# A change to a kernel

A Trainium2 kernel in raw Bass. Each change is traced through the code before it is run; then its result is given, and at the end why.

## The inputs

From the reference program:

~~~python
kernel_name = 'mk_macaron_d1_jaxref_r8_90f061'
~~~

The reference program's inputs, by name, type and shape:

~~~text
L0_attn_x: float32 [8, 1024, 128]
L0_attn_W_in: float32 [128, 772]
L0_attn_conv_w: float32 [512, 4]
L0_attn_conv_b: float32 [512]
L0_attn_dt_bias: float32 [4]
L0_attn_A_log: float32 [4]
L0_attn_D: float32 [4]
L0_attn_norm_w: float32 [256]
L0_attn_W_out: float32 [256, 128]
L0_ffn_router_w: float32 [8, 128]
L0_ffn_w_gate: float32 [8, 128, 256]
L0_ffn_w_up: float32 [8, 128, 256]
L0_ffn_w_down: float32 [8, 256, 128]
~~~

## The kernel

This version passes the check below. Parts that the changes do not touch are left out, as marked.

~~~python
import concourse.bass as bass
from concourse import mybir
from contextlib import ExitStack
P = 128
D = 128
BATCH, SEQ = 8, 1024
N = BATCH * SEQ
TILES = N // P
E = 8
H = 256
WROW = 4 * H + 4 * D
DOWN = 4 * H
LN_EPS = 1e-5
INNER = 2 * D
HEADS, HD = 4, 64
STATE = 128
CONV = INNER + 2 * STATE
CH = CONV // P
CONV_K = 4
ZW = INNER + HEADS
CT = SEQ // P
# ... lines 22 to 30 left out
AX = mybir.AxisListType
ds = bass.ds
class Group:
    def __init__(self, index, first, tiles, pair, x_home, y_home):
        self.index, self.first, self.tiles, self.pair = index, first, tiles, pair
        self.x_home, self.y_home = x_home, y_home
        self.end = first + tiles
        self.pairs = tiles + SPARE
        self.pair_end = pair + self.pairs
def groups_of(sizes, x_homes, y_homes):
    out, first, pair = [], 0, 0
    for i, (n, x_home, y_home) in enumerate(zip(sizes, x_homes, y_homes)):
        out.append(Group(i, first, n, pair, x_home, y_home))
        first, pair = out[-1].end, out[-1].pair_end
# ... lines 45 to 47 left out
LAYER1 = groups_of((8, 8, 12, 16, 20), (0, 1, 2, 0, 1), (0, 1, 2, 3, 4))
LAYER2 = groups_of((24, 16, 16, 8), (3, 1, 2, 0), (4, 1, 2, 0))
PAIRS1, PAIRS2 = LAYER1[-1].pair_end, LAYER2[-1].pair_end
MOST = max(Y_HOMES)
SOON = 2 * SEQ // P
class Chain:
    def __init__(self, eng, sem, base=0):
        self.eng, self.sem, self.base, self.n = eng, sem, base, 0
    def __call__(self, ins):
        ins.then_inc(self.sem, 1)
        self.n += 1
        self.eng.wait_ge(self.sem, self.base + self.n)
def bc(ap, shape):
    return ap.broadcast_to(shape)
def need(eng, sem, count):
    if count > 0:
        eng.wait_ge(sem, count)
def build(nc, io, out):
    ctx = ExitStack()
    with ctx:
        def sb(name, shape, dt=fp32):
            return ctx.enter_context(nc.sbuf_tensor(name, shape, dt))
        def sem(name):
            return ctx.enter_context(nc.semaphore(name))
        b_x = ctx.enter_context(nc.psum_tensor("bank0", [P, 512], fp32))
        b_r = ctx.enter_context(nc.psum_tensor("bank1", [P, 512], fp32))
# ... lines 74 to 77 left out
        x_sb = sb("x_sb", [P, TILES, D])
# ... lines 79 to 83 left out
        after = sb("after", [P, P])
# ... lines 85 to 103 left out
        xd_dram = [nc.dram_tensor(f"x_dispatched{h}", ((2 * (n + SPARE) - 1) * P, D), fp32, kind="Internal").ap()
# ... lines 105 to 107 left out
        def rsqrt(c, r, v, tmp):
            c(nc.vector.tensor_scalar(r.bitcast(i32), v.bitcast(i32), -0.5, float(0x5F3759DF), ALU.mult, ALU.add))
            for _ in range(3):
                c(nc.vector.tensor_tensor(tmp, r, r, ALU.mult))
                c(nc.vector.scalar_tensor_tensor(out=tmp, in0=tmp, scalar=-0.5, in1=v, op0=ALU.mult, op1=ALU.mult))
                c(nc.vector.scalar_tensor_tensor(out=r, in0=tmp, scalar=1.5, in1=r, op0=ALU.add, op1=ALU.mult))
        class Norms:
# ... lines 115 to 119 left out
            def __init__(self):
                self.st = sb("ln_stats", [P, CT, 6])
                self.mv = sb("ln_moments", [P, CT, 2])
                self.var = sb("ln_var", [P, CT])
                self.tmp = sb("ln_newton", [P, CT])
                self.rstd = sb("ln_rstd", [P, CT])
                self.shift = sb("ln_shift", [P, CT])
                self.more = sb("ln_rstd_and_one", [P, CT])
# ... lines 128 to 140 left out
            def act(self, act, b, h, rstd=None, shift=None):
                rstd = self.rstd[:] if rstd is None else rstd
                shift = self.shift[:] if shift is None else shift
                for c in range(4 * h, 4 * h + 4):
                    last = nc.scalar.activation(xn_sb[:, CT * b + c, :], x_sb[:, CT * b + c, :], ACT.Identity,
                                                bias=shift[:, c:c + 1], scale=rstd[:, c:c + 1])
                last.then_inc(self.s_done, 1)
            def plus(self, act, b, h, more=None, shift=None):
                more = self.more[:] if more is None else more
                shift = self.shift[:] if shift is None else shift
# ... lines 151 to 155 left out
        norms = Norms()
        class MixerWeights:
            STEPS = CONV_K + 2
            def __init__(self, tb):
                self.w_in = tb("w_in", [D, ZW + CONV])
                self.cw = tb("conv_w_rows", [D, CONV_K, CONV])
                self.scaled = tb("w_scaled", [D, CONV])
                self.norm_w = tb("norm_w", [P, 2])
                self.s_in = sem("mixer_weights_in")
                self.s_a = sem("mixer_a_exp")
                self.s_al = sem("mixer_a_clamped")
                self.s_chain = sem("mixer_weights_chain")
# ... lines 168 to 197 left out
        class Setup:
            FILLS = [(0, 0, 23), (1, 0, 23), (2, 0, 31), (0, 23, 39), (1, 23, 47), (3, 0, 55), (2, 31, 39)]
            def __init__(self):
# ... lines 201 to 209 left out
            def load_x(self, sp, b):
                sp.dma_start(x_sb[:, CT * b:CT * b + CT, :],
                             io["x"][b * SEQ:(b + 1) * SEQ, :].rearrange("(t p) d -> p t d", p=P)).then_inc(self.s_x[b], 16)
# ... lines 213 to 218 left out
            def fill(self, eng, part):
                home, first, end = self.FILLS[part]
                eng.wait_ge(self.s_zero, 1)
                at = first * P
                for n, r in (((end - first) // 4 * 4, 4), ((end - first) % 4, (end - first) % 4)):
                    if n:
                        to = xd_dram[home][at:at + n * P, :].rearrange("(j p r) d -> p j (r d)", p=P, r=r)
                        eng.dma_start(to, bc(zeros[:, 0:r * D].unsqueeze(1), list(to.shape))).then_inc(self.s_fill[part], 16)
                        at += n * P
            def wait_filled(self, eng, part):
                _, first, end = self.FILLS[part]
# ... lines 230 to 269 left out
        row = [sb("row1", [P, TILES], i32), sb("row2", [P, TILES], i32)]
        expert_of = sb("expert_of", [P, 2 * max(PAIRS1, PAIRS2)], i32)
        class Apart:
            def __init__(self):
                self.s_cleared = sem("cleared")
                self.n = 0
# ... lines 276 to 280 left out
        class Combine:
# ... lines 282 to 284 left out
            def __init__(self, tb, layer, groups):
                self.shift = TILES * layer
                self.rows = [yd_dram[g.y_home][0:(2 * g.pairs - 1) * P, :] for g in groups for _ in range(g.tiles)]
                self.y_in = [[tb(f"y_in{i}{k}", [P, D]) for k in range(2)] for i in range(4)]
# ... lines 289 to 302 left out
            def dve(self, dve, t):
# ... lines 304 to 309 left out
                nc.vector.scalar_tensor_tensor(out=x_sb[:, t, :], in0=y[1][:], scalar=gate[:, 1, t:t + 1],
                                               in1=x_sb[:, t, :], op0=ALU.mult, op1=ALU.add).then_inc(self.s_both, 1)
        class Router:
            def __init__(self, tag, tb, groups):
# ... lines 314 to 338 left out
                self.s_ms = sem(f"{tag}_moments")
# ... lines 340 to 343 left out
                self.s_lread = sem(f"{tag}_logits_read")
# ... lines 345 to 348 left out
                self.s_cread = sem(f"{tag}_counts_read")
                self.s_row = sem(f"{tag}_rows_known")
                self.s_tab = sem(f"{tag}_experts_known")
                self.s_gt = sem(f"{tag}_sigmoid")
                self.s_sent = [sem(f"{tag}_rows_sent{i}") for i in range(4)]
                self.chained = 0
            def stats(self, dve, c, tiles, first):
# ... lines 356 to 372 stand in the diff
            def normed(self, act, k, first, rstd, shift):
                for t in (2 * k, 2 * k + 1):
                    j = t - first
                    last = nc.scalar.activation(xn_sb[:, t, :], x_sb[:, t, :], ACT.Identity,
                                                bias=shift[:, j:j + 1], scale=rstd[:, j:j + 1])
                last.then_inc(self.s_xn, 1)
            def turn(self, pe, k, ps, reused):
                pe.wait_ge(self.s_xn, k + 1)
                need(pe, self.s_xT, k - reused + 1)
                for j in range(2):
                    last = pe.transpose(ps[:, j * P:(j + 1) * P], xn_sb[:, 2 * k + j, :], ident[:])
                last.then_inc(self.s_tr, 1)
            def xT_copy(self, act, k, ps):
                need(act, self.s_lg, k - 3)
                act.wait_ge(self.s_tr, k + 1)
                nc.scalar.activation(self.xT[k % 4][:], ps, ACT.Copy).then_inc(self.s_xT, 1)
            def logits(self, pe, k, ps, taken):
                need(pe, self.s_lread, taken)
                pe.wait_ge(self.s_xT, k + 1)
                for j in range(2):
                    last = pe.matmul(ps[:, j * E:(j + 1) * E], self.xT[k % 4][:, j * P:(j + 1) * P], rw_sb[:],
                                     start=True, stop=True)
                last.then_inc(self.s_lg, 1)
            def take(self, dve, first, n, group_first, ps, taken):
                dve.wait_ge(self.s_lg, (first + n) // 2)
                j = first - group_first
# ... lines 399 to 413 stand in the diff
                    c(nc.vector.scalar_tensor_tensor(out=logit, in0=self.sel[:, 0, 0:n, :], scalar=-3e38,
                                                     in1=logit, op0=ALU.mult, op1=ALU.add))
            def select(self, dve, c, g):
                n = g.tiles
                need(dve, self.s_cnt, g.index)
                nc.vector.tensor_tensor(self.selb[:, 0:n, :], self.sel[:, 0, 0:n, :], self.sel[:, 1, 0:n, :], ALU.add
                                        ).then_inc(self.s_selb, 1)
                dve.wait_ge(self.s_selb, g.index + 1)
                c(nc.vector.tensor_reduce(self.base[:], self.selb[:, 0:n, :].rearrange("p t e -> p e t"), AX.X, ALU.add))
                nc.vector.tensor_copy(self.tsum[:], self.base[:]).then_inc(self.s_ts, 1)
            def counts(self, pe, g, ps, ps_total):
                n = g.tiles
                pe.wait_ge(self.s_selb, g.index + 1)
                need(pe, self.s_cread, g.index)
                s = self.selb
                pe.matmul(ps, before_bf[:], s[:, 0:n, :].rearrange("p t e -> p (t e)"), start=True, stop=False)
                for j in range(n - 1):
                    pe.matmul(ps[:, (j + 1) * E:].rearrange("p (t e) -> p t e", e=E), ones_bf[:],
# ... lines 432 to 441 stand in the diff
                ns = [P, E, n]
                c(nc.vector.tensor_tensor(self.cmp8t[:, :, 0:n], bc(self.count[:].unsqueeze(2), ns),
# ... lines 444 to 465 stand in the diff
                cmp = self.cmpslot[:, 0:m, :]
                c(nc.vector.tensor_tensor(cmp, bc(tile_no[:, 0:m].unsqueeze(2), ns), bc(self.first[:].unsqueeze(1), ns), ALU.is_ge))
                c(nc.vector.tensor_reduce(self.slotf[:, 0:m], cmp, AX.X, ALU.add))
                nc.vector.tensor_scalar(expert_of[:, 2 * g.pair:2 * g.pair_end], self.slotf[:, 0:m], -1.0, None, ALU.add
                                        ).then_inc(self.s_tab, 1)
            def sigmoid(self, act):
                act.wait_ge(self.s_selb, len(self.groups))
# ... lines 473 to 481 left out
            def scatter(self, pool, g, t, apart=False):
                if t == g.first:
                    pool.wait_ge(self.s_row, g.index + 1)
# ... lines 485 to 492 left out
            def scatter_paced(self, pool, ex, g, t, pair):
                if pair >= 0:
                    pool.wait_ge(ex.s_gu, pair + 1)
                self.scatter(pool, g, t, g.first > 0)
            def wait_sent(self, eng, tiles):
# ... lines 498 to 505 stand in the diff
                self.xr = first_rows.xr if first_rows else [tb(f"xr{i}", [P, 2, D]) for i in range(XB)]
                self.xh = [tb(f"xh{i}", [D, 2 * P], f32r) for i in range(3)]
                self.xl = [tb(f"xl{i}", [D, 2 * P], f32r) for i in range(3)]
# ... lines 509 to 515 left out
                self.s_xr = first_rows.s_xr if first_rows else [sem(f"{tag}_rows_in{i}") for i in range(XB)]
# ... lines 517 to 532 left out
            def rows(self, home, i):
                at = 2 * (i - self.group[i].pair) * P
                return home[at:at + self.live(i) * P, :].rearrange("(j p) d -> p j d", p=P)
            def load(self, sp, i):
# ... lines 537 to 539 left out
                if i == self.group[i].pair:
                    self.router.wait_sent(sp, self.group[i].end)
                sp.dma_start(self.xr[i % XB][:, 0:self.live(i), :], self.rows(xd_dram[self.group[i].x_home], i)).then_inc(self.s_xr[i % XB], 16)
            def store(self, sp, i):
                sp.wait_ge(self.s_y, i + 1)
                need(sp, self.s_yo[i % 2], 16 * (i // 2))
                sp.dma_start(self.rows(yd_dram[self.group[i].y_home], i), self.yr[i % 2][:, 0:self.live(i), :]).then_inc(self.s_yo[i % 2], 16)
# ... lines 547 to 549 left out
            def registers(self, pe, i):
                g = self.group[i]
                if (i - g.pair) % 4 == 0:
                    pe.wait_ge(self.router.s_tab, g.index + 1)
# ... lines 554 to 559 left out
            def weights(self, i, u):
                return w_res[:, ds(self.offsets[2 * i + u], 1), :].rearrange("p e f -> p (e f)")
            def out_bank(self, i):
# ... lines 563 to 569 stand in the diff
                need(pe, self.s_xl, i)
                for u in range(self.live(i)):
                    last = pe.transpose(b_x[:, u * P:(u + 1) * P], self.xr[i % XB][:, u, :], ident[:])
                last.then_inc(self.s_tr, 1)
# ... lines 574 to 593 left out
            def down(self, pe, i):
                pe.wait_ge(self.s_hl, i + 1)
                self.out_bank_free(pe, i)
                for u in range(self.live(i)):
                    w = self.weights(i, u)
                    to = self.out_bank(i)[:, u * 2 * D:(u + 1) * 2 * D]
                    for c in range(2):
                        at = DOWN + c * 2 * D
# ... lines 602 to 685 left out
        class FirstRows:
            def __init__(self, tb, g):
                self.g = g
                self.xr = [tb(f"xr{i}", [P, 2, D]) for i in range(XB)]
                self.s_xr = [sem(f"e2_rows_in{i}") for i in range(XB)]
            def load(self, sp, router):
                router.wait_sent(sp, self.g.end)
                for i in range(XB):
                    rows = xd_dram[self.g.x_home][2 * i * P:2 * (i + 1) * P, :].rearrange("(j p) d -> p j d", p=P)
                    sp.dma_start(self.xr[i][:], rows).then_inc(self.s_xr[i], 16)
        class LastRows:
            def __init__(self, tb):
# ... lines 698 to 719 stand in the diff
        def mixer(tmp, r, s_w2, setup, first_rows, kept):
            def tb(name, shape, dt=fp32):
                return tmp.enter_context(nc.sbuf_tensor(name, shape, dt))
# ... lines 723 to 729 left out
            e1 = tb("softplus_e", [P, CT, HEADS])
# ... lines 731 to 743 left out
            junk = tb("squares", [P, INNER])
            junk2 = tb("squares2", [P, D])
            yT = tb("yT", [P, INNER])
# ... lines 747 to 753 stand in the diff
            stmp = tb("state_decayed", [STATE, HEADS, HD])
            b_acc, b_z, b_seg, b_g, b_tok, b_y, b_up = banks[0:2], banks[2], banks[3], banks[4], banks[5], banks[6], banks[7]
            s_tr = sem("m_turned")
# ... lines 757 to 790 left out
            groups = [(k, h) for h in range(2) for k in range(CH)]
# ... lines 792 to 795 left out
            STATS, MOMENTS, NORM, TURN, LOGITS, CHOOSE, COUNTS = (6, 7), 9, 10, 11, 13, 14, 15
# ... lines 797 to 799 left out
            SEND = [CT * g.end // CT + COUNTS + 1 for g in LAYER2[0:2]]
# ... lines 801 to 805 left out
            def sends(t):
                for g in LAYER2[0:2]:
                    at = g.first + 2 * (t - SEND[g.index])
# ... lines 809 to 812 left out
            with nc.Block(no_gpsimd_drain=True) as block:
# ... lines 814 to 853 left out
                def _(pe):
                    def turn(b):
                        for h in range(2):
                            pe.wait_ge(norms.s_done, 2 * b + h + 1)
                            if b or h:
                                pe.wait_ge(s_ce, 8 * b)
                            for j in range(4):
                                last = pe.transpose(b_acc[h][:, j * P:(j + 1) * P], xn_sb[:, CT * b + 4 * h + j, :], ident[:])
                            last.then_inc(s_tr, 1)
                    def conv(b, g, first_tap=0, last_tap=CONV_K - 1):
# ... lines 864 to 870 left out
                        for tap in range(first_tap, last_tap + 1):
                            at = 1 + tap + 512 * h
# ... lines 873 to 877 left out
                    def zdt(b, c):
# ... lines 879 to 881 left out
                        at = 4 + P * c
# ... lines 883 to 896 left out
                    def front(t):
# ... lines 898 to 906 left out
                        if c == 0:
                            every = da[b % 2][:].rearrange("p c h -> p (c h)")
                            at, n = INNER + STATE, CT * HEADS
# ... lines 910 to 1144 left out
                def _(dve):
                    ch = Chain(dve, norms.s_chain, norms.chained)
                    rc = Chain(dve, r.s_ch)
# ... lines 1148 to 1227 left out
                    def factors(b):
# ... lines 1229 to 1251 left out
                        if b < B:
                            nc.vector.scalar_tensor_tensor(out=shift2[:, 0:high - CT], in0=mv2[:, 0:high - CT, 0], scalar=-1.0,
                                                           in1=rstd3[:, CT:high], op0=ALU.mult, op1=ALU.mult).then_inc(s_fac, 1)
                    def finish_rows(b):
                        dve.wait_ge(norms.s_plus, 2 * b + 2)
# ... lines 1257 to 1272 left out
                    for t in range(TILES):
# ... lines 1274 to 1289 left out
                        for q in range(ROUTED):
                            for n in range(2):
                                if since(t, q, STATS[n]) == 0:
                                    at = CT * q + 4 * n
                                    r.stats(dve, rc, range(at, at + 4), CT * q)
                            if since(t, q, LOGITS) == 0:
                                r.take(dve, CT * q, CT, GROUP_OF[q].first, b_g[:, 0:CT * E], q)
                            if since(t, q, CHOOSE) == 0 and q in LAST_OF:
                                for k in range(2):
                                    r.choose(dve, rc, LAST_OF[q], k)
# ... lines 1300 to 1307 stand in the diff
        R_LG, R_TOT = 2 * P, 2 * P + MOST * E
        b_rx = b_r[:, 0:2 * P]
# ... lines 1310 to 1384 stand in the diff
                @block.sync
                def _(sp):
                    setup.load_x(sp, 0)
                    sp.dma_start(rw_sb[:], io["router_wT"]).then_inc(setup.s_rw, 16)
                    setup.load_x(sp, 1)
                    setup.fill(sp, 0)
                    setup.load_x(sp, 2)
                    setup.load_x(sp, 3)
# ... lines 1393 to 1398 stand in the diff
                        if i >= LAG:
                            ex.store(sp, i - LAG)
                    sp.wait_ge(setup.s_wst, 16 * E)
                    ex.wait_stored(sp, PAIRS1)
                @block.gpsimd
                def _(pool):
                    setup.pool(pool)
# ... lines 1406 to 1412 stand in the diff
                        pool.wait_ge(ex.s_gu, BACK + t + 1)
                        combine.pool(pool, t, True)
                @block.tensor
                def _(pe):
                    pe.wait_ge(setup.s_const, 1)
                    pe.wait_ge(setup.s_rw, 16)
                    for g in LAYER1[0:2]:
                        for k in granules(g):
                            r.turn(pe, k, prologue_bank(k), 4)
# ... lines 1422 to 1429 stand in the diff
                        for s in beside:
# ... lines 1431 to 1456 stand in the diff
                            mixer_weights.load(act)
                        if i - BACK - 6 - CT in (0, 2):
                            act.wait_ge(norms.s_factors, 1)
# ... lines 1460 to 1462 left out
                def _(dve):
                    c = Chain(dve, r.s_ch)
                    ln_chain = Chain(dve, norms.s_chain)
                    def loaded(g):
                        for b in range(g.first // CT, (g.end + CT - 1) // CT):
                            dve.wait_ge(setup.s_x[b], 16)
                    def choose(g):
                        r.take(dve, g.first, g.tiles, g.first, b_r[:, R_LG:R_LG + g.tiles * E], g.index)
                        for k in range(2):
# ... lines 1472 to 1479 stand in the diff
                        r.stats(dve, c, range(g.first, g.end), g.first)
                        r.moments(dve, c, g.first, g.tiles)
                    dve.wait_ge(setup.s_const, 1)
# ... lines 1483 to 1485 left out
                    r.stats(dve, c, range(LAYER1[2].first, LAYER1[2].end), LAYER1[2].first)
                    r.moments(dve, c, LAYER1[2].first, LAYER1[2].tiles)
                    choose(LAYER1[1])
# ... lines 1489 to 1495 stand in the diff
                        for n in (1, 2):
                            g = LAYER1[2 + n]
                            if i in STATS[n]:
                                if i == STATS[n][0]:
                                    loaded(g)
                                at = g.first + 4 * (i - STATS[n][0])
# ... lines 1502 to 1518 left out
                    norms.chained = ln_chain.n
                    mixer_weights.dve_end(dve)
        def last_stage(tmp, r, s_w2, setup, first_rows, last_rows):
# ... lines 1522 to 1538 stand in the diff
                for t in range(g.first, g.end):
                    FETCH.append(max(g.pair_end + SETTLED, FETCH[-1] + 1 if FETCH else ALL_SENT))
            with nc.Block(no_gpsimd_drain=True) as block:
                @block.sync
                def _(sp):
# ... lines 1544 to 1548 left out
                    for b in range(BATCH):
                        combine.wait_done(sp, CT * (b + 1))
                        sp.dma_start(out[b * SEQ:(b + 1) * SEQ, :].rearrange("(t p) d -> p t d", p=P),
                                     x_sb[:, CT * b:CT * b + CT, :]).then_inc(s_out, 16)
                    sp.wait_ge(s_out, 16 * BATCH)
                @block.gpsimd
                def _(pool):
                    setup.wait_filled(pool, 6)
# ... lines 1557 to 1559 left out
                    for g in LAYER2:
                        ex.wait_stored(pool, g.pair_end)
                        for t in range(g.first, g.end):
                            if FETCH[t] < PAIRS2:
                                pool.wait_ge(ex.s_gu, FETCH[t] + 1)
                            combine.pool(pool, t, FETCH[t] < PAIRS2)
                @block.tensor
                def _(pe):
                    for i in range(-2, PAIRS2 + 2):
                        if i == 0:
                            pe.wait_ge(ex.s_w, 16 * E)
# ... lines 1571 to 1578 left out
                            s.act(act, i)
                        if i == SIGMOID:
                            r.sigmoid(act)
# ... lines 1582 to 1597 stand in the diff
                            combine.dve(dve, FETCH.index(i - LANDING))
                    for t in range(TILES):
                        if FETCH[t] + LANDING > PAIRS2 + 1:
                            combine.dve(dve, t)
        setup = Setup()
# ... lines 1603 to 1605 left out
        with ExitStack() as tmp:
            r2 = Router("r2", lambda name, shape, dt=fp32: tmp.enter_context(nc.sbuf_tensor(f"r2_{name}", shape, dt)), LAYER2)
            s_w2 = sem("e2_weights_loaded")
            def kept(name, shape, dt=fp32):
                return tmp.enter_context(nc.sbuf_tensor(f"kept_{name}", shape, dt))
            first_rows = FirstRows(kept, LAYER2[0])
            last_rows = LastRows(kept)
# ... lines 1613 to 1636 left out
~~~

## The check

Each version is built for the chip and then run in the instruction-level simulator with its race detector on. The run must end, and the outputs must be finite and agree with the reference within bounds. A version can fail by a data race, a semaphore race, a deadlock, NaN or inf, wrong values, a read of memory that it has not written, or a refusal by the build. The simulator fills memory that was never written with NaN and refuses most reads of bytes that still belong to an earlier tile. The race detector takes semaphore waits and drains, with what follows from them, as order. Queue order serves between TensorE's matmuls and transposes, except in the row-tile case below; on another engine it does not order a compute instruction's write after an earlier compute instruction's read, whatever the distance. It also counts as data races, when nothing orders them, two engines on one PSUM bank and 32-partition quadrant, reads included; two matmuls from different row tiles of one tiling mode into one bank and quadrant; and two Pool instructions in which different Q7 cores both read or both write the same 16 partitions, the cores being counted from each operand's start partition. A wait on an engine's compute instruction covers its earlier compute instructions. Most reads of SBUF or PSUM bytes last written under another tensor's name are refused, padding included.

## Change 1, to the kernel above

~~~diff
--- before.py
+++ after.py
@@ -356,17 +356,18 @@
                 for t in tiles:
                     last = nc.vector.bn_stats(self.st[:, t - first, :], x_sb[:, t, :])
                 c(last)
-            def moments(self, dve, c, first, n):
-                for j in range(n):
+            def moments(self, dve, c, first, n, at=0):
+                s = slice(at, at + n)
+                for j in range(at, at + n):
                     last = nc.vector.bn_aggr(self.mv[:, j, :], self.st[:, j, :])
                 c(last)
-                self.factors(dve, c, first, n)
-            def factors(self, dve, c, first, n):
-                c(nc.vector.tensor_scalar(self.var[:, 0:n], self.mv[:, 0:n, 1], LN_EPS, None, ALU.add))
+                c(nc.vector.tensor_scalar(self.var[:, s], self.mv[:, s, 1], LN_EPS, None, ALU.add))
                 need(dve, self.s_xn, first // 2)
-                rsqrt(c, self.rstd[:, 0:n], self.var[:, 0:n], self.newton[:, 0:n])
-                nc.vector.scalar_tensor_tensor(out=self.shift[:, 0:n], in0=self.mv[:, 0:n, 0], scalar=-1.0,
-                                               in1=self.rstd[:, 0:n], op0=ALU.mult, op1=ALU.mult).then_inc(self.s_ms, 1)
+                rsqrt(c, self.rstd[:, s], self.var[:, s], self.newton[:, s])
+                self.shifts(dve, s)
+            def shifts(self, dve, s):
+                nc.vector.scalar_tensor_tensor(out=self.shift[:, s], in0=self.mv[:, s, 0], scalar=-1.0,
+                                               in1=self.rstd[:, s], op0=ALU.mult, op1=ALU.mult).then_inc(self.s_ms, 1)
             def norm(self, act, k, part, first):
                 act.wait_ge(self.s_ms, part + 1)
                 self.normed(act, k, first, self.rstd[:], self.shift[:])
@@ -399,15 +400,22 @@
                 nc.vector.tensor_copy(self.logit[:, j:j + n, :], ps.rearrange("p (j e) -> p j e", e=E)
                                       ).then_inc(self.s_lread, 1)
                 dve.wait_ge(self.s_lread, taken + 1)
-            def choose(self, dve, c, g, k):
+            def best_of(self, dve, c, g, k):
                 n = g.tiles
                 tiles = slice(g.first, g.end)
                 full = [P, n, E]
-                logit, work, work2 = self.logit[:, 0:n, :], self.work[:, 0:n, :], self.work2[:, 0:n]
+                logit, work = self.logit[:, 0:n, :], self.work[:, 0:n, :]
                 best = self.best[:, k, tiles]
                 c(nc.vector.tensor_reduce(best, logit, AX.X, ALU.max))
                 c(nc.vector.tensor_tensor(work, logit, bc(best.unsqueeze(2), full), ALU.is_equal))
                 c(nc.vector.tensor_tensor(work, work, bc(rank8[:].unsqueeze(1), full), ALU.mult))
+            def choose(self, dve, c, g, k):
+                self.best_of(dve, c, g, k)
+                self.pick(dve, c, g, k)
+            def pick(self, dve, c, g, k):
+                n = g.tiles
+                full = [P, n, E]
+                logit, work, work2 = self.logit[:, 0:n, :], self.work[:, 0:n, :], self.work2[:, 0:n]
                 c(nc.vector.tensor_reduce(work2, work, AX.X, ALU.max))
                 c(nc.vector.tensor_tensor(self.sel[:, k, 0:n, :], work, bc(work2.unsqueeze(2), full), ALU.is_equal))
                 if k == 0:
@@ -432,10 +440,8 @@
                               bc(s[:, j:j + 1, :], [P, n - 1 - j, E]), start=False, stop=(j == n - 2))
                 pe.wait_ge(self.s_ts, g.index + 1)
                 pe.matmul(ps_total, ones_bf[:], self.tsum[:], start=True, stop=True).then_inc(self.s_cnt, 1)
-            def bases(self, dve, c, g, ps, ps_total):
+            def needs(self, dve, c, g, ps_total):
                 n = g.tiles
-                full = [P, n, E]
-                at = self.at[:, 0:n, :]
                 dve.wait_ge(self.s_ts, g.index + 1)
                 dve.wait_ge(self.s_cnt, g.index + 1)
                 c(nc.vector.tensor_copy(self.count[:], ps_total))
@@ -444,22 +450,26 @@
                                           bc(thresh[:, 0:n].unsqueeze(1), ns), ALU.is_gt))
                 c(nc.vector.tensor_reduce(self.need[:], self.cmp8t[:, :, 0:n], AX.X, ALU.add))
                 c(nc.vector.tensor_tensor(self.cmp8[:], bc(self.need[:].unsqueeze(1), [P, E, E]), earlier8[:], ALU.mult))
+            def bases(self, dve, c, g, ps):
+                n = g.tiles
+                full = [P, n, E]
+                at = self.at[:, 0:n, :]
                 c(nc.vector.tensor_reduce(self.first[:], self.cmp8[:], AX.X, ALU.add))
                 c(nc.vector.tensor_scalar(self.base[:], self.first[:], float(P), None, ALU.mult))
                 nc.vector.tensor_tensor(at, ps.rearrange("p (j e) -> p j e", e=E), bc(self.base[:].unsqueeze(1), full), ALU.add
                                         ).then_inc(self.s_cread, 1)
                 dve.wait_ge(self.s_cread, g.index + 1)
-            def rows(self, dve, c, g):
+            def rows(self, dve, c, g, k):
                 n = g.tiles
                 tiles = slice(g.first, g.end)
                 work, work2, at = self.work[:, 0:n, :], self.work2[:, 0:n], self.at[:, 0:n, :]
-                for k in range(2):
-                    c(nc.vector.tensor_tensor(work, at, self.sel[:, k, 0:n, :], ALU.mult))
-                    c(nc.vector.tensor_reduce(work2, work, AX.X, ALU.add))
-                    last = nc.vector.tensor_copy(row[k][:, tiles], work2)
-                    if k == 0:
-                        c(last)
-                last.then_inc(self.s_row, 1)
+                c(nc.vector.tensor_tensor(work, at, self.sel[:, k, 0:n, :], ALU.mult))
+                c(nc.vector.tensor_reduce(work2, work, AX.X, ALU.add))
+                last = nc.vector.tensor_copy(row[k][:, tiles], work2)
+                if k == 0:
+                    c(last)
+                else:
+                    last.then_inc(self.s_row, 1)
             def table(self, dve, c, g):
                 m = 2 * g.pairs
                 ns = [P, m, E]
@@ -498,8 +508,8 @@
                 for s in self.s_sent:
                     eng.wait_ge(s, 16 * (tiles // 2))
         class Experts:
-            def __init__(self, tag, tb, groups, router, two_banks, first_rows=None):
-                self.groups, self.router, self.two_banks = groups, router, two_banks
+            def __init__(self, tag, tb, groups, router, two_banks, takes, first_rows=None):
+                self.groups, self.router, self.two_banks, self.takes = groups, router, two_banks, takes
                 self.group = [g for g in groups for _ in range(g.pairs)]
                 self.pairs = len(self.group)
                 self.loaded = XB if first_rows else 0
@@ -563,7 +573,7 @@
                 return b_r if i >= self.two_banks and (i - self.two_banks) % 2 == 0 else b_dn
             def out_bank_free(self, pe, i):
                 if i == self.two_banks:
-                    pe.wait_ge(self.router.s_cread, len(self.groups))
+                    pe.wait_ge(self.router.s_lread, self.takes)
                 need(pe, self.s_y, i - 1 if i >= self.two_banks else i)
             def turn(self, pe, i):
                 pe.wait_ge(self.s_xr[i % XB], 16 * (i // XB + 1))
@@ -698,22 +708,25 @@
                 self.ob = tb("out_rows1", [P, CT, D])
                 self.ssq = tb("ssq1", [P, CT])
                 self.ssq2 = tb("ssq21", [P, CT])
-                self.tn = tb("newton", [P, 3 * CT])
-                self.var3 = tb("factor_var", [P, 3 * CT])
-                self.rstd3 = tb("factor_rstd", [P, 3 * CT])
                 self.s_q2 = sem("m_ssq2")
                 self.s_x2 = sem("m_new_x")
-            def finish(self, dve, ch):
-                var, rstd, tn = self.var3[:, 0:CT], self.rstd3[:, 0:CT], self.tn[:, 0:CT]
+            def factors(self, dve, ch, r):
+                rows, route = slice(CT, 2 * CT), slice(0, CT)
                 dve.wait_ge(self.s_q2, CT * BATCH)
-                ch(nc.vector.tensor_scalar(var, self.ssq[:], 1.0 / INNER, LN_EPS, ALU.mult, ALU.add))
-                ch(nc.vector.tensor_scalar(tn, self.ssq2[:], 1.0 / D, None, ALU.mult))
-                ch(nc.vector.scalar_tensor_tensor(out=var, in0=var, scalar=LN_EPS, in1=tn, op0=ALU.mult, op1=ALU.add))
-                rsqrt(ch, rstd, var, tn)
+                ch(nc.vector.tensor_scalar(r.var[:, rows], self.ssq[:], 1.0 / INNER, LN_EPS, ALU.mult, ALU.add))
+                ch(nc.vector.tensor_scalar(r.newton[:, rows], self.ssq2[:], 1.0 / D, None, ALU.mult))
+                for j in range(CT):
+                    nc.vector.bn_aggr(r.mv[:, j, :], r.st[:, j, :])
+                ch(nc.vector.scalar_tensor_tensor(out=r.var[:, rows], in0=r.var[:, rows], scalar=LN_EPS, in1=r.newton[:, rows],
+                                                  op0=ALU.mult, op1=ALU.add))
+                ch(nc.vector.tensor_scalar(r.var[:, route], r.mv[:, route, 1], LN_EPS, None, ALU.add))
+                rsqrt(ch, r.rstd[:, 0:2 * CT], r.var[:, 0:2 * CT], r.newton[:, 0:2 * CT])
+                r.shifts(dve, route)
+            def finish(self, dve, r):
                 dve.wait_ge(norms.s_plus, 2 * BATCH)
                 for c in range(CT):
                     t = TILES - CT + c
-                    last = nc.vector.scalar_tensor_tensor(out=x_sb[:, t, :], in0=self.ob[:, c, :], scalar=self.rstd3[:, c:c + 1],
+                    last = nc.vector.scalar_tensor_tensor(out=x_sb[:, t, :], in0=self.ob[:, c, :], scalar=r.rstd[:, CT + c:CT + c + 1],
                                                           in1=x_sb[:, t, :], op0=ALU.mult, op1=ALU.add)
                 last.then_inc(self.s_x2, 1)
                 dve.wait_ge(self.s_x2, BATCH)
@@ -747,7 +760,9 @@
             ob = [tb("out_rows0", [P, CT, D]), kept.ob]
             ssq = [tb("ssq0", [P, CT]), kept.ssq]
             ssq2 = [tb("ssq20", [P, CT]), kept.ssq2]
-            tn, var3, rstd3 = kept.tn, kept.var3, kept.rstd3
+            tn = tb("newton", [P, 3 * CT])
+            var3 = tb("factor_var", [P, 3 * CT])
+            rstd3 = tb("factor_rstd", [P, 3 * CT])
             mv2 = tb("factor_moments", [P, 2 * CT, 2])
             shift2 = tb("factor_shift", [P, 2 * CT])
             rstd_one = tb("factor_rstd_and_one", [P, CT])
@@ -1300,8 +1315,10 @@
                                 r.select(dve, rc, LAST_OF[q])
                             if since(t, q, COUNTS) == 0 and q in LAST_OF:
                                 g = LAST_OF[q]
-                                r.bases(dve, rc, g, b_g[:, 0:g.tiles * E], b_g[:, 384:384 + E])
-                                r.rows(dve, rc, g)
+                                r.needs(dve, rc, g, b_g[:, 384:384 + E])
+                                r.bases(dve, rc, g, b_g[:, 0:g.tiles * E])
+                                for k in range(2):
+                                    r.rows(dve, rc, g, k)
                                 r.table(dve, rc, g)
                     r.chained = rc.n
                     norms.chained += ch.n
@@ -1310,75 +1327,101 @@
         def logits_at(g, k):
             at = R_LG + (2 * k - g.first) * E
             return b_r[:, at:at + 2 * E]
-        def counts_at(g, bank=b_r):
-            return bank[:, 0:g.tiles * E], bank[:, R_TOT:R_TOT + E]
-        class Beside:
-            def __init__(self, r, g, part, part_first, taken, start, norm_first=None):
-                self.r, self.g, self.part, self.part_first, self.taken, self.start = r, g, part, part_first, taken, start
+        def counts_at(g):
+            return b_x[:, 2 * P:2 * P + g.tiles * E], b_x[:, R_TOT:R_TOT + E]
+        BEST1, PICK1, BEST2, PICK2, SELECT, COUNT, NEEDS, BASES, ROWS1, ROWS2, TABLE = range(11)
+        CLOSE = (0, 0, 1, 1, 1, 2, 2, 2, 3, 3, 4)
+        EVEN = (0, 0, 1, 1, 2, 3, 3, 4, 4, 5, 5)
+        WIDE = (0, 1, 2, 2, 3, 4, 4, 5, 6, 7, 8)
+        AHEAD_OF_PAIRS = (0, 0, 1, 1, 2, 3, 3, 3, 4, 4, 5)
+        class Placing:
+            def __init__(self, r, g, part_first, taken, chosen, stages):
+                self.r, self.g, self.part_first, self.taken, self.chosen = r, g, part_first, taken, chosen
+                self.stages = stages
+                self.rows_known = chosen + stages[ROWS2]
+                self.known = chosen + stages[TABLE]
+            def pe(self, pe, i):
+                if i == self.chosen + self.stages[COUNT]:
+                    self.r.counts(pe, self.g, *counts_at(self.g))
+            def act(self, act, i):
+                pass
+            def dve(self, dve, c, i):
+                def now(stage):
+                    return i == self.chosen + self.stages[stage]
+                places, totals = counts_at(self.g)
+                if now(BEST1):
+                    n = self.g.end - self.part_first
+                    at = R_LG + (self.part_first - self.g.first) * E
+                    self.r.take(dve, self.part_first, n, self.g.first, b_r[:, at:at + n * E], self.taken)
+                    self.r.best_of(dve, c, self.g, 0)
+                if now(PICK1):
+                    self.r.pick(dve, c, self.g, 0)
+                if now(BEST2):
+                    self.r.best_of(dve, c, self.g, 1)
+                if now(PICK2):
+                    self.r.pick(dve, c, self.g, 1)
+                if now(SELECT):
+                    self.r.select(dve, c, self.g)
+                if now(NEEDS):
+                    self.r.needs(dve, c, self.g, totals)
+                if now(BASES):
+                    self.r.bases(dve, c, self.g, places)
+                if now(ROWS1):
+                    self.r.rows(dve, c, self.g, 0)
+                if now(ROWS2):
+                    self.r.rows(dve, c, self.g, 1)
+                if now(TABLE):
+                    self.r.table(dve, c, self.g)
+        class Beside(Placing):
+            def __init__(self, r, g, part, part_first, taken, start, stages, norm_first=None):
+                self.part, self.start = part, start
                 self.norm_first = part_first if norm_first is None else norm_first
                 self.k0 = part_first // 2
                 self.nk = g.end // 2 - self.k0
-                self.chosen = start + self.nk
-                self.placed = self.chosen + 2
-                self.known = self.placed + 2
+                super().__init__(r, g, part_first, taken, start + self.nk, stages)
             def pe(self, pe, i):
                 k = i - self.start
                 if 0 <= k - 1 < self.nk:
                     self.r.logits(pe, self.k0 + k - 1, logits_at(self.g, self.k0 + k - 1), self.taken)
                 if k == 0:
                     need(pe, self.r.s_lread, self.taken)
-                    need(pe, self.r.s_cread, self.g.index)
                 if 0 <= k < self.nk:
                     self.r.turn(pe, self.k0 + k, b_rx, 1)
-                if i == self.placed:
-                    self.r.counts(pe, self.g, *counts_at(self.g))
+                super().pe(pe, i)
             def act(self, act, i):
                 k = i - self.start
                 if 0 <= k < self.nk:
                     self.r.xT_copy(act, self.k0 + k, b_rx)
                 if 0 <= k + 1 < self.nk:
                     self.r.norm(act, self.k0 + k + 1, self.part, self.norm_first)
-            def dve(self, dve, c, i):
-                if i == self.chosen:
-                    n = self.g.end - self.part_first
-                    at = (self.part_first - self.g.first) * E
-                    self.r.take(dve, self.part_first, n, self.g.first, b_r[:, R_LG + at:R_LG + at + n * E], self.taken)
-                    self.r.choose(dve, c, self.g, 0)
-                if i == self.chosen + 1:
-                    self.r.choose(dve, c, self.g, 1)
-                    self.r.select(dve, c, self.g)
-                if i == self.placed:
-                    self.r.bases(dve, c, self.g, *counts_at(self.g))
-                if i == self.placed + 1:
-                    self.r.rows(dve, c, self.g)
-                if i == self.known:
-                    self.r.table(dve, c, self.g)
         def first_stage(tmp, mixer_weights, setup):
             def tb(name, shape, dt=fp32):
                 return tmp.enter_context(nc.sbuf_tensor(f"f1_{name}", shape, dt))
             r = Router("r1", tb, LAYER1)
             combine = Combine(tb, 0, LAYER1)
-            beside = [Beside(r, g, g.index, g.first, g.index, start) for g, start in zip(LAYER1[2:], (-2, 6, 17))]
-            ex = Experts("e1", tb, LAYER1, r, beside[-1].placed + 1)
+            early = LAYER1[2]
+            beside = [Placing(r, early, early.first, early.index, -3, AHEAD_OF_PAIRS)]
+            for g, start, stages in zip(LAYER1[3:], (5, 15), (EVEN, WIDE)):
+                beside.append(Beside(r, g, g.index, g.first, g.index, start, stages))
+            ex = Experts("e1", tb, LAYER1, r, beside[-1].chosen + 2, len(LAYER1))
             SIGMOID = beside[-1].known
             GATES = SIGMOID + 1
             WEIGHTS = 38
-            BEHIND = LAYER1[2].first - beside[0].known + 1
-            BACK = TILES - BEHIND
-            def released(g, t):
-                if g.index < 2:
-                    return -1
-                return beside[0].known + (t - g.first) * 10 // 11 if g.index == 2 else t - BEHIND
+            BACK = PAIRS1 - SOON - 13
+            def released(g):
+                return LAYER1[g.index - 3].pair_end if g.index >= 3 else -1
             LOADS = 26
-            LATE_X = {-2: 4, -1: 5, 3: 6, 4: 7}
-            STATS = {1: range(-1, 3), 2: range(9, 14)}
-            MOMENTS = {1: 3, 2: 14}
+            STATS = {1: range(0, 4), 2: range(9, 14)}
+            MOMENTS = {1: 4, 2: 14}
             LAG = 8
             first_banks = (b_h, b_dn)
             def group_with(t):
                 return [g for g in LAYER1 if g.first <= t < g.end][0]
             def prologue_bank(k):
                 return banks[2 + k % 4][:, 0:2 * P]
+            def first_counts_at(g):
+                bank = first_banks[g.index]
+                return bank[:, 0:g.tiles * E], bank[:, R_TOT:R_TOT + E]
             def granules(g):
                 return range(g.first // 2, g.end // 2)
             with nc.Block(no_gpsimd_drain=True) as block:
@@ -1393,6 +1436,11 @@
                     for e in range(E):
                         setup.load_raw(sp, e)
                     setup.fill(sp, 1)
+                    setup.load_x(sp, 4)
+                    setup.load_x(sp, 5)
+                    setup.fill(sp, 2)
+                    setup.load_x(sp, 6)
+                    setup.load_x(sp, 7)
                     for i in range(PAIRS1 + LAG):
                         if i < PAIRS1:
                             ex.load(sp, i)
@@ -1406,7 +1454,7 @@
                     for g in LAYER1:
                         setup.wait_filled(pool, g.index)
                         for t in range(g.first, g.end):
-                            r.scatter_paced(pool, ex, g, t, released(g, t))
+                            r.scatter_paced(pool, ex, g, t, released(g))
                     for t in range(SOON):
                         if t in (g.first for g in LAYER1):
                             ex.wait_stored(pool, group_with(t).pair_end)
@@ -1422,8 +1470,13 @@
                             if k > g.first // 2:
                                 r.logits(pe, k - 1, logits_at(g, k - 1), g.index)
                         r.logits(pe, g.end // 2 - 1, logits_at(g, g.end // 2 - 1), g.index)
-                        r.counts(pe, g, *counts_at(g, first_banks[g.index]))
-                    for i in range(-4, PAIRS1 + 2):
+                        r.counts(pe, g, *first_counts_at(g))
+                    for k in granules(early):
+                        r.turn(pe, k, prologue_bank(k), 4)
+                        if k > early.first // 2:
+                            r.logits(pe, k - 1, logits_at(early, k - 1), early.index)
+                    r.logits(pe, early.end // 2 - 1, logits_at(early, early.end // 2 - 1), early.index)
+                    for i in range(-3, PAIRS1 + 2):
                         if i == 0:
                             pe.wait_ge(setup.s_split, E)
                         ex.pe_step(pe, i)
@@ -1431,26 +1484,25 @@
                             s.pe(pe, i)
                 @block.scalar
                 def _(act):
-                    for g in LAYER1[0:2]:
+                    def normalise(g):
                         for k in granules(g):
                             r.norm(act, k, g.index, g.first)
                             if k > g.first // 2:
                                 r.xT_copy(act, k - 1, prologue_bank(k - 1))
                         r.xT_copy(act, g.end // 2 - 1, prologue_bank(g.end // 2 - 1))
+                    for g in LAYER1[0:2]:
+                        normalise(g)
                     for e in range(E):
                         setup.high(act, e)
-                    for i in range(-4, PAIRS1 + 2):
+                    normalise(early)
+                    for i in range(-3, PAIRS1 + 2):
                         ex.act_step(act, i)
                         for s in beside:
                             s.act(act, i)
                         if i == SIGMOID:
                             r.sigmoid(act)
-                        if i in LATE_X:
-                            setup.load_x(act, LATE_X[i])
-                        if i == 0:
-                            setup.fill(act, 2)
-                        if i in (10, 14):
-                            setup.fill(act, 3 if i == 10 else 4)
+                        if i in (6, 10):
+                            setup.fill(act, 3 if i == 6 else 4)
                         if i >= 6 and i % 8 == 6 and i // 8 < E:
                             setup.store(act, i // 8)
                         if i == LOADS:
@@ -1472,8 +1524,11 @@
                             r.choose(dve, c, g, k)
                         r.select(dve, c, g)
                     def place(g):
-                        r.bases(dve, c, g, *counts_at(g, first_banks[g.index]))
-                        r.rows(dve, c, g)
+                        places, totals = first_counts_at(g)
+                        r.needs(dve, c, g, totals)
+                        r.bases(dve, c, g, places)
+                        for k in range(2):
+                            r.rows(dve, c, g, k)
                         r.table(dve, c, g)
                     for g in LAYER1[0:2]:
                         loaded(g)
@@ -1489,7 +1544,7 @@
                     place(LAYER1[1])
                     for e in range(E):
                         setup.low(dve, e)
-                    for i in range(-4, PAIRS1 + 2):
+                    for i in range(-3, PAIRS1 + 2):
                         ex.dve_step(dve, i)
                         for s in beside:
                             s.dve(dve, c, i)
@@ -1522,17 +1577,17 @@
             combine = Combine(lambda name, shape, dt=fp32: tmp.enter_context(nc.sbuf_tensor(f"f2_{name}", shape, dt)), 1, LAYER2)
             s_out = sem("out_stored")
             last = LAYER2[3]
-            beside = [Beside(r, LAYER2[2], 0, CT * (BATCH - 2), BATCH - 2, 2),
-                      Beside(r, last, 0, last.first, BATCH - 1, 10, CT * (BATCH - 2))]
+            beside = [Beside(r, LAYER2[2], 0, CT * (BATCH - 2), BATCH - 2, -1, CLOSE),
+                      Beside(r, last, 1, last.first, BATCH - 1, 6, WIDE, CT * (BATCH - 2))]
             ex = Experts("e2", lambda name, shape, dt=fp32: tmp.enter_context(nc.sbuf_tensor(f"e2_{name}", shape, dt)),
-                         LAYER2, r, beside[1].placed + 1, first_rows)
+                         LAYER2, r, beside[1].chosen + 2, BATCH, first_rows)
             ex.s_w = s_w2
             SIGMOID = beside[1].known
             GATES = SIGMOID + 1
             LAG = 8
             SETTLED = 3
             LANDING = 3
-            FIRST_SENT = beside[0].known
+            FIRST_SENT = beside[0].rows_known
             ALL_SENT = FIRST_SENT + TILES - LAYER2[2].first
             FETCH = []
             for g in LAYER2:
@@ -1582,16 +1637,19 @@
                 @block.vector
                 def _(dve):
                     c = Chain(dve, r.s_ch, r.chained)
-                    last_rows.finish(dve, Chain(dve, norms.s_chain, norms.chained))
                     for i in range(-2, PAIRS2 + 2):
                         ex.dve_step(dve, i)
+                        if i == -2:
+                            last_rows.factors(dve, Chain(dve, norms.s_chain, norms.chained), r)
+                        if i == -1:
+                            last_rows.finish(dve, r)
                         for s in beside:
                             s.dve(dve, c, i)
-                        if i < 0:
-                            at = last.first + 4 * (i + 2)
+                        if i in (0, 1):
+                            at = last.first + 4 * i
                             r.stats(dve, c, range(at, at + 4), CT * (BATCH - 2))
-                        if i == 0:
-                            r.moments(dve, c, CT * (BATCH - 2), 2 * CT)
+                        if i == 2:
+                            r.moments(dve, c, CT * (BATCH - 2), CT, CT)
                         if i == GATES:
                             r.gates(dve, c)
                         if i - LANDING in FETCH:
~~~

### Trace

1. Hunks in order.
- Router `moments` gains `at`. `factors` goes inline and `shifts` is split off (st, mv, var, newton, rstd, shift; `s_ms`).
- `choose` becomes `best_of` plus `pick` (work, work2, best, sel).
- `bases` becomes `needs` plus `bases` (count, need, cmp8, first, at; `s_cread`). `rows` takes `k` (`s_row`).
- Experts gain `takes`. `out_bank_free` waits `s_lread` in place of `s_cread`.
- LastRows loses tn, var3 and rstd3, and uses r's buffers. The mixer allocates those three itself.
- The mixer's callers follow the new signatures.
- `counts_at` moves from b_r to b_x columns 256 up. `Placing` and the stage tables are new.
- First stage: group 2 is routed in the prologue, with new starts, STATS, MOMENTS, `released`, BACK, and fills and x loads on sync.
- Last stage: starts -1 and 6, `factors` at -2, `finish` at -1, and moments in two parts.

2. Split moments. `s = slice(at, at + n)` with the default at=0 gives the old slices. In the last stage `r.moments(dve, c, CT * (BATCH - 2), CT, CT)` covers 8..15. Stats at i=0,1 write `t - 48`, that is 8..11 and 12..15, so all eight entries exist by i=2. Part 0 uses 0..7: `bn_aggr(r.mv[:, j, :], r.st[:, j, :])` for tiles 48..55. The removed call aggregated 16 entries while its own stage wrote only 8..15, so 0..7 came from the mixer; these are the same bytes under the same name. Closed.

3. `s_ms` counts. `shifts(dve, route)` at i=-2 makes 1, and moments at i=2 makes 2. `norm` waits `part + 1`: part 0 starts at ACT step -2, and part 1 at step 5 (start 6, k+1=0). For tiles 56..63, j = t - 48 = 8..15. Could DVE overwrite rstd 8..15 while `finish` still reads `r.rstd[:, CT + c...]`? `finish` ends with `dve.wait_ge(self.s_x2, BATCH)` before step 0. Closed.

4. `factors` ordering. The eight unchained bn_aggr precede a `ch(...)` whose wait covers them, and mv is read only after it. `rsqrt` is chained over 0:16, and `shifts` reads a finished rstd. var, newton and rstd already served 0:2*CT, so the bounds hold. Closed.

5. Stage algorithm. Can `work` be lost between BEST and PICK? WIDE has BEST1 at 0, PICK1 at 1, BEST2 and PICK2 at 2. Group 2 uses steps -3..2, group 3 (start 5, nk 8, chosen 13) 13..18, and group 4 (start 15, nk 10, chosen 25) 25..33. The last stage has 3..7 and 10..18. No router intervals overlap, so work, sel, cmp8 and at survive. Row and table increments remain one per group. Closed.

6. b_r reuse. Group 4's turns begin at 15 and wait `s_lread` 4. Group 3's take is the fourth, at step 13. `two_banks` = 27 waits 5 takes, and the fifth is at step 25. In the last stage the mixer takes 0..5 and the besides 6 and 7, making 8 = BATCH, with two_banks 12 and the last take at 10. ACT's xT copies are covered because each `logits` waits `s_xT`. The dropped `s_cread` wait guarded counts that no longer sit in b_r. Closed.

7. Prologue for group 2. PE logits wait `s_lread` 2, satisfied by choose of groups 0 and 1. `s_ms` 3 comes from the moments before `choose(LAYER1[1])`. Its take at -3 waits `s_lg` 14 = 28 // 2. Group 3's moments at step 4 wait `s_xn` 14, which `normalise(early)` delivers before step -3. ACT's norm at step 4 waits DVE's step 4, whose dve_step precedes it and needs only ACT's earlier act_step. No cycle is visible.

8. Scatter release. The fills give SPARE = 4 (23 = 2*12-1), so pair ends are 12, 24, 40, 60, 84. Group 3 reuses home 0 after s_gu 13, and group 4 home 1 after s_gu 25. By then pairs 0..11 and 12..23 have been read. Home 2 holds only group 2 in this layer, so it needs no pacing. ACT fills parts 3 and 4 at steps 6 and 10, before those releases. Sync issues fill 2 before any pair load. Closed.

9. Counts in b_x. Places use columns 256.. and totals begin at R_TOT; expert transposes use 0..255. `start=True` clears bits, not data. The count matmuls run together on one queue, so no transpose clears bits between their accumulations. Values hold.

10. The bank rule for b_x: could PE turns, the ACT split or counts meet DVE's reads in `needs` and `bases`? `turn` prints `need(pe, self.s_xl, i)`, and `needs` waits `s_cnt`, which lies after the whole pe_step of that step. `needs` therefore follows that step's turn. The next turn waits for an xl whose place in dve_step is left out, as are pe_step and act_step. If something in the left-out steps holds that turn back until the router part has read, the bank is quiet, for EVEN and WIDE bases one step later too. If xl comes last in dve_step, the next turn can meet the read. The printed lines settle neither. `counts` additionally waits `s_selb` from an earlier DVE step.

11. Deadlock over `needs`: the old `bases` waited `s_cnt` in the same step as its counts, and PE issues counts after pe_step as before. The new wait has the same dependence. Closed.

12. Space: tn, var3 and rstd3 move from kept to the mixer, which already overlapped kept, so the mixer peak does not grow. The new instructions keep the old operand kinds, and no GpSimd instruction gets a PSUM operand. Closed.

13. Weighing: semaphore counts, buffer lifetimes and indices all agree. The riskiest new access is DVE's read of `counts_at` in b_x beside expert transposes. It rests on `need(pe, self.s_xl, i)`, `s_cnt` and unprinted step order. Nothing printed proves a conflict, so a pass is somewhat more likely, with a PSUM bank race as the main alternative.

Verdict before the run: it passes the check (chance of passing: 58 in 100).

### Result

The version failed with a data race.

~~~text
PsumBankConflict: PSUM bank conflict (core 0): Activation READ(bank0) and the earlier PE WRITE(bank0) both use PSUM bank 0, partitions 0-31, and nothing orders them: the earlier instruction is PE instruction #99 and engine Activation is only synchronized with PE instructions through #86.
Prior Instruction I-1742 :  PE Matmult wait:S[r1_tile_sums]>=3 out=[dt.float32@bank0_set+448:[[512, 128], [1, 8]]] in=[dt.bfloat16@f1_tsum_set:[[8, 128], [1, 8]], dt.bfloat16@ones_bf_set:[[128, 128], [1, 128]]] start_tensor_calc=True stop_tensor_calc=True tile_size=(128, 128) tile_position=(0, 0)  update:S[r1_counted]++1
Current Instruction I-8574 : ACT Activation wait:S[e1_x_turned]>=3 out=[dt.float32r@f1_xh2_set:[[256, 128], [1, 256]]] in=[dt.float32@bank0_set:[[512, 128], [1, 256]], 0, 1, 0] func=ActivationFunctionType.Copy  update:S[e1_x_high]++1
~~~

## Trying a fix

Step 10 of the trace looked at this bank but cleared it with the DVE reads in mind. PE #99 is the message's write at bank0 column 448, waiting `r1_tile_sums` >= 3; ACT's copy into `f1_xh2` waits `e1_x_turned` >= 3, pair 2's turn. Group 2's 13 count matmuls directly follow #86, without waiting for that copy; `counts_at` on `b_x` set it off. Waits in `b_x` would rest on left-out step order, so both stages return to `b_r`, guarded by `s_cread`.

~~~diff
--- before.py
+++ after.py
@@ -574,5 +574,5 @@
             def out_bank_free(self, pe, i):
                 if i == self.two_banks:
-                    pe.wait_ge(self.router.s_lread, self.takes)
+                    pe.wait_ge(self.router.s_cread, len(self.groups))
                 need(pe, self.s_y, i - 1 if i >= self.two_banks else i)
             def turn(self, pe, i):
@@ -1329,8 +1329,8 @@
             return b_r[:, at:at + 2 * E]
         def counts_at(g):
-            return b_x[:, 2 * P:2 * P + g.tiles * E], b_x[:, R_TOT:R_TOT + E]
+            return b_r[:, 0:g.tiles * E], b_r[:, R_TOT:R_TOT + E]
         BEST1, PICK1, BEST2, PICK2, SELECT, COUNT, NEEDS, BASES, ROWS1, ROWS2, TABLE = range(11)
         CLOSE = (0, 0, 1, 1, 1, 2, 2, 2, 3, 3, 4)
-        EVEN = (0, 0, 1, 1, 2, 3, 3, 4, 4, 5, 5)
+        EVEN = (0, 0, 1, 1, 1, 2, 2, 2, 3, 4, 5)
         WIDE = (0, 1, 2, 2, 3, 4, 4, 5, 6, 7, 8)
         AHEAD_OF_PAIRS = (0, 0, 1, 1, 2, 3, 3, 3, 4, 4, 5)
@@ -1339,4 +1339,5 @@
                 self.r, self.g, self.part_first, self.taken, self.chosen = r, g, part_first, taken, chosen
                 self.stages = stages
+                self.placed = chosen + stages[BASES]
                 self.rows_known = chosen + stages[ROWS2]
                 self.known = chosen + stages[TABLE]
@@ -1386,4 +1387,5 @@
                 if k == 0:
                     need(pe, self.r.s_lread, self.taken)
+                    need(pe, self.r.s_cread, self.g.index)
                 if 0 <= k < self.nk:
                     self.r.turn(pe, self.k0 + k, b_rx, 1)
@@ -1404,5 +1406,5 @@
             for g, start, stages in zip(LAYER1[3:], (5, 15), (EVEN, WIDE)):
                 beside.append(Beside(r, g, g.index, g.first, g.index, start, stages))
-            ex = Experts("e1", tb, LAYER1, r, beside[-1].chosen + 2, len(LAYER1))
+            ex = Experts("e1", tb, LAYER1, r, beside[-1].placed + 1, len(LAYER1))
             SIGMOID = beside[-1].known
             GATES = SIGMOID + 1
@@ -1581,5 +1583,5 @@
                       Beside(r, last, 1, last.first, BATCH - 1, 6, WIDE, CT * (BATCH - 2))]
             ex = Experts("e2", lambda name, shape, dt=fp32: tmp.enter_context(nc.sbuf_tensor(f"e2_{name}", shape, dt)),
-                         LAYER2, r, beside[1].chosen + 2, BATCH, first_rows)
+                         LAYER2, r, beside[1].placed + 1, BATCH, first_rows)
             ex.s_w = s_w2
             SIGMOID = beside[1].known
~~~

`b_x` is left to the experts. In `b_r`, `counts` follows the take through `s_selb`, and turns wait `s_cread`. At step 15 PE issues group 3's counts before group 4's turn, and DVE reads them in that same step, so the wait can end. `two_banks` becomes 31 and 16, after bases at 30 and 15. Space is unchanged, and `takes` stays unused. The main risk is a second fault that this early stop hid, in the last stage or the scatter release; a pass is more likely. Chance of passing: 72 in 100.

The patched version passed the check.

The pass confirms that the counts' place in `b_x` was the fault, and the patch cures it; no chip ran it. It gives up that place and the earlier second output bank: `two_banks` goes from 27 and 12 to 31 and 16. Group 3's middle stages move closer, and group 4's first turn waits for group 3's bases. The unused `takes` could go. No hunk was tested alone. The note before the patch says that step 10 cleared this bank; step 10 in fact left the DVE reads there unsettled.

## Why change 1 failed

The deciding rule is the detector's, and the PSUM page of the Trainium skill agrees: two engines on one PSUM bank and quadrant need an order, reads included, whatever the columns. Before the change the counts of the groups routed beside the pairs lay in `b_r`, where each ACT copy precedes its logits through `s_xT`, and the take precedes `s_selb`.

A chip could give wrong results: the page measured TensorE writes against ScalarE reads raising PSUM_COLLISION with wrong data. Whether this pair overlaps in time on a chip was not run.

The trace in hindsight. Step 10 went wrong. It named "the ACT split" but tested only DVE's reads against PE's turns, and ended on "`counts` additionally waits `s_selb` from an earlier DVE step" as if that helped. The reverse direction, the counts' own write against a pending ACT read of the last transposes, was never tested.

`turn` guards its rewrite of b_x with `need(pe, self.s_xl, i)`; `counts` has only `s_selb`, `s_cread` and `s_ts`. Group 2's `s_selb` and `s_ts` come from SELECT at step -1, so nothing printed makes them follow ACT's read, and the message finds no such order. Step 9 checked bits and columns in b_x, which says nothing about engines sharing a bank. Step 13 then named DVE's read as the riskiest access and leaned on a wait that comes before a turn, not before the counts. The recounted pair ends, starts and take counts in steps 5, 6 and 8 hold.

To carry over. When PSUM results move into a bank another pipeline uses, check that the new write is ordered with every access that another engine makes to that bank in the same 32-partition quadrant, whatever the columns, as well as that its own readers finish before the next write there.
